# A change to a kernel

A Trainium2 kernel in Tile. Each change is traced through the code before it is run; then its result is given, and at the end why.

## The inputs

From the reference program:

~~~python
kernel_name = 'mk_recurrent_d2_jaxref_r8_8e7c6c'
~~~

The reference program's inputs, by name, type and shape:

~~~text
L0_attn_x: float32 [1, 2048, 128]
L0_attn_Wq: float32 [128, 128]
L0_attn_bq: float32 [128]
L0_attn_Wk: float32 [128, 128]
L0_attn_bk: float32 [128]
L0_attn_Wv: float32 [128, 128]
L0_attn_bv: float32 [128]
L0_ffn_Wqkv: float32 [384, 128]
L0_ffn_bqkv: float32 [384]
L0_ffn_Wo: float32 [128, 128]
L0_ffn_bo: float32 [128]
L0_ffn_g1: float32 [128]
L0_ffn_be1: float32 [128]
L0_ffn_g2: float32 [128]
L0_ffn_be2: float32 [128]
L0_ffn_Wg: float32 [8, 128]
L0_ffn_W1: float32 [8, 128, 512]
L0_ffn_b1: float32 [8, 512]
L0_ffn_W2: float32 [8, 512, 128]
L0_ffn_b2: float32 [8, 128]
L1_attn_W_qkv: float32 [128, 384]
L1_attn_W_out: float32 [128, 128]
L1_ffn_g1: float32 [128]
L1_ffn_g2: float32 [128]
L1_ffn_Wq: float32 [128, 128]
L1_ffn_Wkc: float32 [32, 128]
L1_ffn_Wvc: float32 [32, 128]
L1_ffn_Wo: float32 [128, 128]
L1_ffn_Wr: float32 [8, 128]
L1_ffn_expert_bias: float32 [8]
L1_ffn_sW1: float32 [128, 128]
L1_ffn_sW2: float32 [128, 128]
L1_ffn_sW3: float32 [128, 128]
L1_ffn_eW1: float32 [8, 128, 128]
L1_ffn_eW2: float32 [8, 128, 128]
L1_ffn_eW3: float32 [8, 128, 128]
~~~

## The kernel

This version passes the check below.

~~~python
import math
from contextlib import ExitStack
import numpy as np
import concourse.bass as bass
import concourse.tile as tile
from concourse import mybir
from concourse.masks import make_identity
from concourse._compat import with_exitstack
F32 = mybir.dt.float32
F32R = mybir.dt.float32r
I32 = mybir.dt.int32
U8 = mybir.dt.uint8
AF = mybir.ActivationFunctionType
ALU = mybir.AluOpType
AX = mybir.AxisListType
PSUM = bass.MemoryType.PSUM
P = 128
T = 2048
NT = T // P
G = 4
NG = NT // G
GW = G * P
E = 8
FC = 4
H0 = 4
DK = P // H0
H1 = 16
HD = P // H1
CS = 64
NC = T // CS
GC = GW // CS
KR = 3 * DK + 2
NS = NT + E - 1
SLOTS = NS * P
WROW = 2 * FC * P + FC + P
NEG = -1.0e38
PACKS = {
    "gate0": [("wv", P), ("woT", P), ("wgT", E), ("bv", 1), ("g1", 1), ("be1", 1)],
    "attn0": [("wqT", P), ("wkT", P), ("wvT", P), ("bq", 1), ("bk", 1)],
    "layer1": [
        ("wqkv", 3 * P), ("wout", P), ("wqT", P), ("wkcT", 3 * DK), ("wvcT", DK), ("woT", P),
        ("wrT", E), ("eb", E), ("g1", 1), ("g2", 1),
    ],
}
ROWS = [("bo", P), ("g1", P), ("be1", P), ("g2", P), ("be2", P), ("bv", P)]
@with_exitstack
def two_layers(ctx: ExitStack, tc: tile.TileContext, a: dict, out: bass.AP):
    nc = tc.nc
    consts = ctx.enter_context(tc.tile_pool(name="consts", bufs=1))
    weights = ctx.enter_context(tc.tile_pool(name="weights", bufs=1))
    keep = ctx.enter_context(tc.tile_pool(name="keep", bufs=1))
    small = ctx.enter_context(tc.tile_pool(name="small", bufs=4))
    dram = ctx.enter_context(tc.tile_pool(name="dram", bufs=1, space=bass.MemoryType.DRAM))
    pss = ctx.enter_context(ExitStack())
    ps_s = pss.enter_context(tc.tile_pool(name="ps_s", bufs=2, space=PSUM))
    ps_t = pss.enter_context(tc.tile_pool(name="ps_t", bufs=2, space=PSUM))
    ps_o = pss.enter_context(tc.tile_pool(name="ps_o", bufs=2, space=PSUM))
    xs = keep.tile([P, NT, P], F32, tag="xs", name="xs")
    x_in = a["x"].rearrange("(n p) d -> p n d", p=P)
    def load_x(g):
        sl = slice(g * G, (g + 1) * G)
        nc.sync.dma_start(xs[:, sl, :], x_in[:, sl, :])
    l0s = ExitStack()
    l0 = l0s.enter_context(tc.tile_pool(name="l0", bufs=1))
    def pack(name, eng, pool):
        parts = PACKS[name]
        t = pool.tile([P, sum(w for _, w in parts)], F32, tag=name, name=name)
        eng.dma_start(t, a[name])
        lo = 0
        out = {}
        for part, w in parts:
            out[part] = t[:, lo : lo + w]
            lo += w
        return out
    load_x(0)
    wg0 = pack("gate0", nc.scalar, l0)
    load_x(1)
    rows_t = l0.tile([P, sum(w for _, w in ROWS)], F32, tag="rows", name="rows")
    nc.scalar.dma_start(rows_t, a["rows"].partition_broadcast(P))
    rows, lo = {}, 0
    for name, w in ROWS:
        rows[name] = rows_t[:, lo : lo + w]
        lo += w
    load_x(2)
    wa0 = pack("attn0", nc.scalar, l0)
    load_x(3)
    ident = consts.tile([P, P], F32, tag="ident", name="ident")
    make_identity(nc, ident)
    sorted_in = dram.tile([SLOTS, P], F32, tag="sorted_in", name="sorted_in")
    sorted_out = dram.tile([SLOTS, P], F32, tag="sorted_out", name="sorted_out")
    zero = consts.tile([P, P], F32, tag="zero", name="zero")
    nc.vector.memset(zero, 0.0)
    nc.sync.dma_start(
        sorted_in.rearrange("(n p) d -> p n d", p=P), zero.unsqueeze(1).to_broadcast([P, NS, P])
    )
    causal = consts.tile([P, P], F32, tag="causal", name="causal")
    nc.gpsimd.memset(causal, 0.0)
    nc.gpsimd.affine_select(
        out=causal, in_=causal, compare_op=ALU.is_ge, fill=NEG, base=0,
        pattern=[[-1, P]], channel_multiplier=1,
    )
    before_t = consts.tile([P, P], F32, tag="before_t", name="before_t")
    nc.gpsimd.memset(before_t, 1.0)
    nc.gpsimd.affine_select(
        out=before_t, in_=before_t, compare_op=ALU.is_gt, fill=0.0, base=0,
        pattern=[[1, P]], channel_multiplier=-1,
    )
    ones_t = consts.tile([P, P], F32, tag="ones_t", name="ones_t")
    nc.vector.memset(ones_t, 1.0)
    rev = consts.tile([P, E], F32, tag="rev", name="rev")
    for e in range(E):
        nc.gpsimd.memset(rev[:, e : e + 1], float(E - e))
    part_i = consts.tile([P, 1], I32, tag="part_i", name="part_i")
    part_f = consts.tile([P, 1], F32, tag="part_f", name="part_f")
    nc.gpsimd.iota(part_i, pattern=[[0, 1]], base=0, channel_multiplier=1)
    nc.vector.tensor_copy(part_f, part_i)
    first_i = consts.tile([P, NS], I32, tag="first_i", name="first_i")
    first_f = consts.tile([P, NS], F32, tag="first_f", name="first_f")
    nc.gpsimd.iota(first_i, pattern=[[P, NS]], base=0, channel_multiplier=0)
    nc.vector.tensor_copy(first_f, first_i)
    def evac(i, dst, src):
        if i % 2 == 0:
            nc.vector.tensor_copy(dst, src)
        else:
            nc.scalar.copy(dst, src)
    def moments(src, tiles, name):
        mv = small.tile([P, len(tiles), 2], F32, tag="mv", name=f"mv_{name}", bufs=6)
        for i, n in enumerate(tiles):
            st = small.tile([P, 6], F32, tag="st", name=f"st_{name}_{n}")
            nc.vector.bn_stats(st, src[:, n, :])
            nc.vector.bn_aggr(mv[:, i, :], st)
        return mv
    def rsqrt(v, eps, name):
        shape = [P, v.shape[1]]
        ve = small.tile(shape, F32, tag="rs_ve", name=f"ve_{name}")
        vh = small.tile(shape, F32, tag="rs_vh", name=f"vh_{name}")
        t = small.tile(shape, F32, tag="rs_t", name=f"t_{name}")
        r = small.tile(shape, F32, tag="rs_r", name=f"r_{name}", bufs=6)
        nc.vector.tensor_scalar(ve, v, eps, None, ALU.add)
        nc.vector.tensor_scalar(vh, ve, -0.5, None, ALU.mult)
        nc.vector.tensor_scalar(
            r.bitcast(I32), ve.bitcast(I32), -0.5, float(0x5F3759DF), ALU.mult, ALU.add
        )
        for _ in range(3):
            nc.vector.tensor_tensor(t, r, r, ALU.mult)
            nc.vector.tensor_tensor(t, t, vh, ALU.mult)
            nc.vector.scalar_tensor_tensor(r, t, 1.5, r, ALU.add, ALU.mult)
        return r
    def normalize(dst, src, g, eps, name):
        tiles = list(range(g * G, (g + 1) * G))
        mv = moments(src, tiles, f"{name}_{g}")
        r = rsqrt(mv[:, :, 1], eps, f"{name}_{g}")
        mr = small.tile([P, G], F32, tag="mr", name=f"mr_{name}_{g}", bufs=6)
        nc.vector.scalar_tensor_tensor(mr, mv[:, :, 0], -1.0, r, ALU.mult, ALU.mult)
        for i, n in enumerate(tiles):
            nc.gpsimd.tensor_scalar(
                dst[:, n, :], src[:, n, :], r[:, i : i + 1], mr[:, i : i + 1], ALU.mult, ALU.add
            )
        return mv, r
    def transpose_group(src, g, name):
        tp = ps_t.tile([P, GW], F32, tag="tp", name=f"tp_{name}_{g}")
        for j in range(G):
            nc.tensor.transpose(tp[:, j * P : (j + 1) * P], src[:, g * G + j, :], ident)
        return tp
    def project(w, rhs, name, m=P):
        ps = ps_o.tile([P, GW], F32, tag="po", name=name)
        nc.tensor.matmul(ps[:m, :], lhsT=w, rhs=rhs, start=True, stop=True)
        return ps
    def project_tokens(lhs, w, g, width, name):
        ps = ps_o.tile([P, GW], F32, tag="po", name=name)
        for j in range(G):
            n = g * G + j
            nc.tensor.matmul(
                ps[:, j * width : (j + 1) * width], lhsT=lhs[:, n * P : (n + 1) * P], rhs=w,
                start=True, stop=True,
            )
        return ps[:, : G * width].rearrange("p (j w) -> p j w", j=G)
    def spread(row, shape=(P, G, P)):
        return row.unsqueeze(1).to_broadcast(list(shape))
    def first_of_largest(v, pool, name, nt=NT):
        mx = pool.tile([P, nt], F32, tag=f"fl_mx{nt}", name=f"flm_{name}", bufs=2)
        oh = pool.tile([P, nt, E], F32, tag=f"fl_oh{nt}", name=f"flo_{name}", bufs=2)
        cm = pool.tile([P, nt], F32, tag=f"fl_cm{nt}", name=f"flc_{name}", bufs=2)
        whole = [P, nt, E]
        nc.vector.tensor_reduce(mx, v, AX.X, ALU.max)
        nc.vector.tensor_tensor(oh, v, mx.unsqueeze(2).to_broadcast(whole), ALU.is_equal)
        nc.vector.tensor_tensor(oh, oh, rev.unsqueeze(1).to_broadcast(whole), ALU.mult)
        nc.vector.tensor_reduce(cm, oh, AX.X, ALU.max)
        nc.vector.tensor_tensor(oh, oh, cm.unsqueeze(2).to_broadcast(whole), ALU.is_equal)
        return mx, oh
    def gate_stream(z, s, g):
        sl = slice(g * G, (g + 1) * G)
        th = l0.tile([P, G, P], F32, tag="th", name=f"th_{z.name}_{g}", bufs=2)
        nc.scalar.activation(th, z[:, sl, :], AF.Tanh, scale=0.5)
        nc.vector.scalar_tensor_tensor(th, th, 1.0, z[:, sl, :], ALU.add, ALU.mult)
        nc.vector.scalar_tensor_tensor(th, th, 0.5, s[:, sl, :], ALU.mult, ALU.mult)
        nc.vector.tensor_tensor(xs[:, sl, :], xs[:, sl, :], th, ALU.add)
    wf = l0.tile([P, P], F32, tag="wf", name="wf")
    bf_r = l0.tile([P, P], F32, tag="bf_r", name="bf_r")
    bv_b = l0.tile([P, P], F32, tag="bv_b", name="bv_b")
    ps = ps_o.tile([P, GW], F32, tag="po", name="wf_ps")
    nc.tensor.matmul(ps[:, :P], lhsT=wg0["wv"], rhs=wg0["woT"], start=True, stop=True)
    nc.vector.tensor_tensor(wf, ps[:, :P], ident, ALU.add)
    nc.vector.tensor_copy(bv_b, wg0["bv"].to_broadcast([P, P]))
    ps = ps_o.tile([P, GW], F32, tag="po", name="bf_ps")
    nc.tensor.matmul(ps[:, :P], lhsT=bv_b, rhs=wg0["woT"], start=True, stop=True)
    nc.vector.tensor_tensor(bf_r, ps[:, :P], rows["bo"], ALU.add)
    xn = l0.tile([P, NT, P], F32, tag="xn", name="xn0")
    xnT = l0.tile([P, T], F32, tag="xnT", name="xnT0")
    y = l0.tile([P, NT, P], F32, tag="y", name="y0")
    yT = l0.tile([P, T], F32, tag="yT", name="yT0")
    lg = l0.tile([P, NT, E], F32, tag="lg", name="lg0")
    qT = l0.tile([P, T], F32, tag="qT", name="qT0")
    kT = l0.tile([P, T], F32, tag="kT", name="kT0")
    val = l0.tile([P, NT, P + 1], F32, tag="val", name="val0")
    s0 = l0.tile([P, NT, P], F32, tag="s0", name="s0")
    nc.vector.memset(val[:, :, P : P + 1], 1.0)
    def f_x(g):
        normalize(xn, xs, g, 1e-5, "x0")
    def f_xt(g):
        cols = slice(g * GW, (g + 1) * GW)
        nc.scalar.copy(xnT[:, cols], transpose_group(xn, g, "xn0"))
        ps = project_tokens(xnT, wf, g, P, f"y0_{g}")
        nc.vector.tensor_tensor(y[:, g * G : (g + 1) * G, :], ps, spread(bf_r), ALU.add)
    def f_qkv(g):
        cols = slice(g * GW, (g + 1) * GW)
        ps = project(wa0["wqT"], xnT[:, cols], f"q0_{g}")
        nc.vector.tensor_scalar(
            qT[:, cols], ps, wa0["bq"], 1.0 / math.sqrt(P), ALU.add, ALU.mult
        )
        ps = project(wa0["wkT"], xnT[:, cols], f"k0_{g}")
        nc.scalar.activation(kT[:, cols], ps, AF.Identity, bias=wa0["bk"])
        ps = project_tokens(xnT, wa0["wvT"], g, P, f"v0_{g}")
        nc.scalar.copy(val[:, g * G : (g + 1) * G, 0:P], ps)
    def f_y(g):
        normalize(y, y, g, 1e-5, "y0")
    def f_yt(g):
        cols = slice(g * GW, (g + 1) * GW)
        tp = transpose_group(y, g, "y0")
        nc.scalar.activation(
            yT[:, cols], tp, AF.Identity, bias=wg0["be1"], scale=wg0["g1"]
        )
        ps = project_tokens(yT, wg0["wgT"], g, E, f"lg0_{g}")
        nc.vector.tensor_copy(lg[:, g * G : (g + 1) * G, :], ps)
    for s in range(NG + 3):
        for lag, f in ((3, f_yt), (2, f_y), (1, f_xt), (2, f_qkv), (0, f_x)):
            if 0 <= s - lag < NG:
                f(s - lag)
    _, sel = first_of_largest(lg, l0, "g0")
    sel2 = sel.rearrange("p n e -> p (n e)")
    ahead = ps_o.tile([P, GW], F32, tag="po", name="ahead")
    nc.tensor.matmul(ahead[:, :P], lhsT=before_t, rhs=sel2, start=True, stop=True)
    count = ps_o.tile([P, GW], F32, tag="po", name="count")
    nc.tensor.matmul(count[:, :P], lhsT=ones_t, rhs=sel.rearrange("p n e -> p e n"), start=True, stop=True)
    cum = l0.tile([P, E * NT + 1], F32, tag="cum", name="cum")
    nc.vector.memset(cum[:, 0:1], 0.0)
    nc.vector.tensor_tensor_scan(
        cum[:, 1:], ones_t, count[:, :P], 0.0, ALU.mult, ALU.add
    )
    lo_e = cum[:, 0 : E * NT].rearrange("p (e n) -> p e n", e=E)[:, :, 0]
    hi_e = cum[:, 1:].rearrange("p (e n) -> p e n", e=E)[:, :, NT - 1]
    room = small.tile([P, E], F32, tag="room", name="room")
    nc.vector.tensor_tensor(room, hi_e, lo_e, ALU.subtract)
    nc.vector.tensor_scalar(room, room, 1.0 / P, 127.0 / 256.0, ALU.mult, ALU.add)
    nc.vector.tensor_scalar(room, room, 8388608.0, None, ALU.add)
    nc.vector.tensor_scalar(room, room, 8388608.0, float(P), ALU.subtract, ALU.mult)
    ends = small.tile([P, E], F32, tag="ends", name="ends")
    nc.vector.tensor_tensor_scan(ends, ones_t[:, :E], room, 0.0, ALU.mult, ALU.add)
    shift = small.tile([P, E], F32, tag="shift", name="shift")
    nc.vector.tensor_tensor(shift, ends, room, ALU.subtract)
    nc.vector.tensor_tensor(shift, shift, lo_e, ALU.subtract)
    whole = [P, NT, E]
    place = l0.tile(whole, F32, tag="place", name="place")
    nc.vector.tensor_tensor(
        place, ahead[:, :P].rearrange("p (n e) -> p n e", e=E),
        cum[:, 0 : E * NT].rearrange("p (e n) -> p n e", e=E), ALU.add,
    )
    nc.vector.tensor_tensor(place, place, shift.unsqueeze(1).to_broadcast(whole), ALU.add)
    nc.vector.tensor_tensor(place, place, sel, ALU.mult)
    slot = l0.tile([P, NT], I32, tag="slot", name="slot")
    slot_f = small.tile([P, NT], F32, tag="slot_f", name="slot_f")
    nc.vector.tensor_reduce(slot_f, place, AX.X, ALU.add)
    nc.vector.tensor_copy(slot, slot_f)
    for n in range(NT):
        ins = nc.gpsimd.indirect_dma_start(
            out=sorted_in[:, :], out_offset=bass.IndirectOffsetOnAxis(ap=slot[:, n : n + 1], axis=0),
            in_=y[:, n, :], in_offset=None,
        )
        tc.declare_no_dep(ins.ins, group="scatter", reason="rows of their own")
        tc.add_to_no_dep_group("scatter", ins.ins)
    owner = l0.tile([P, NS, E], F32, tag="owner", name="owner")
    nc.vector.tensor_tensor(
        owner, ends.unsqueeze(1).to_broadcast([P, NS, E]),
        first_f.unsqueeze(2).to_broadcast([P, NS, E]), ALU.is_le,
    )
    owned = small.tile([P, NS], F32, tag="owned", name="owned")
    nc.vector.tensor_reduce(owned, owner, AX.X, ALU.add)
    nc.vector.tensor_scalar(owned, owned, float(E - 1), float(P), ALU.min, ALU.mult)
    wrow = l0.tile([P, NS], I32, tag="wrow", name="wrow")
    nc.vector.tensor_scalar(wrow, owned, part_f, None, ALU.add)
    def causal_scores(n):
        width = (n + 1) * P
        q = qT[:, n * P : (n + 1) * P]
        halves = [(lo, min(lo + 1024, width)) for lo in range(0, width, 1024)]
        mx = small.tile([P, 2], F32, tag="mx", name=f"mx{n}")
        pr = l0.tile([P, T], F32, tag="probs", name=f"probs{n}", bufs=2)
        held = []
        for i, (lo, hi) in enumerate(halves):
            s = ps_s.tile([P, 1024], F32, tag="s", name=f"s{n}_{i}")
            for c in range(lo, hi, 512):
                ce = min(c + 512, hi)
                nc.tensor.matmul(
                    s[:, c - lo : ce - lo], lhsT=q, rhs=kT[:, c:ce], start=True, stop=True
                )
            if hi == width:
                d = s[:, hi - lo - P : hi - lo]
                nc.vector.tensor_tensor(d, d, causal, ALU.add)
            nc.vector.tensor_reduce(
                mx[:, i : i + 1], s[:, : hi - lo], AX.X, ALU.max, negate=len(halves) == 1
            )
            held.append((lo, hi, s))
        neg = mx[:, 0:1]
        if len(halves) == 2:
            neg = small.tile([P, 1], F32, tag="neg", name=f"neg{n}")
            nc.vector.tensor_reduce(neg, mx, AX.X, ALU.max, negate=True)
        for lo, hi, s in held:
            nc.scalar.activation(pr[:, lo:hi], s[:, : hi - lo], AF.Exp, bias=neg)
        return pr
    def causal_close(n, pr):
        nk = n + 1
        po = ps_o.tile([P, GW], F32, tag="po", name=f"av{n}")
        blocks = [list(range(lo, min(lo + G, nk))) for lo in range(0, nk, G)]
        def turn(i):
            tp = ps_t.tile([P, GW], F32, tag="tp", name=f"pt{n}_{i}")
            for j, k in enumerate(blocks[i]):
                nc.tensor.transpose(
                    tp[:, j * P : (j + 1) * P], pr[:, k * P : (k + 1) * P], ident
                )
            pt = l0.tile([P, GW], F32, tag="pt", name=f"pts{n}_{i}", bufs=3)
            w = len(blocks[i]) * P
            evac(i, pt[:, :w], tp[:, :w])
            return pt
        turned = turn(0)
        for i, ks in enumerate(blocks):
            pt = turned
            if i + 1 < len(blocks):
                turned = turn(i + 1)
            yield
            for j, k in enumerate(ks):
                nc.tensor.matmul(
                    po[:, : P + 1], lhsT=pt[:, j * P : (j + 1) * P], rhs=val[:, k, :],
                    start=k == 0, stop=k == nk - 1,
                )
        rec = small.tile([P, 1], F32, tag="rec", name=f"rec{n}")
        nc.vector.reciprocal(rec, po[:, P : P + 1])
        nc.vector.scalar_tensor_tensor(
            s0[:, n, :], po[:, :P], rec, rows["bv"], ALU.mult, ALU.add
        )
    def causal_rows(tiles):
        before = None
        for n in tiles:
            pr = causal_scores(n)
            yield
            if before is not None:
                yield from causal_close(*before)
            before = (n, pr)
        yield from causal_close(*before)
    y2 = l0.tile([P, NT, P], F32, tag="y2", name="y2")
    wts, xts, hts, outs = {}, {}, {}, {}
    def expert_weights(t):
        w = l0.tile([P, WROW], F32, tag="wt", name=f"wt{t}", bufs=4)
        nc.gpsimd.indirect_dma_start(
            out=w, out_offset=None, in_=a["f0_experts"],
            in_offset=bass.IndirectOffsetOnAxis(ap=wrow[:, t : t + 1], axis=0),
        )
        wts[t] = w
    def expert_rows(t):
        k = min(G, NS - t)
        xr = l0.tile([P, G, P], F32, tag="xr", name=f"xr{t}", bufs=2)
        nc.sync.dma_start(
            xr[:, :k, :],
            sorted_in[t * P : (t + k) * P, :].rearrange("(n p) d -> p n d", p=P),
        )
        return xr, k
    def expert_turn(t, xr, k):
        tp = ps_t.tile([P, GW], F32, tag="tp", name=f"xt{t}")
        for j in range(k):
            nc.tensor.transpose(tp[:, j * P : (j + 1) * P], xr[:, j, :], ident)
        xt = l0.tile([P, GW], F32, tag="xt", name=f"xts{t}", bufs=2)
        nc.vector.tensor_scalar(
            xt[:, : k * P], tp[:, : k * P], wg0["g1"], wg0["be1"], ALU.mult, ALU.add
        )
        for j in range(k):
            xts[t + j] = xt[:, j * P : (j + 1) * P]
    def expert_first(t):
        w = wts[t]
        ps = ps_s.tile([P, 1024], F32, tag="s", name=f"eh{t}")
        ht = l0.tile([P, FC, P], F32, tag="ht", name=f"ht{t}", bufs=2)
        for f in range(FC):
            nc.tensor.matmul(
                ps[:, f * P : (f + 1) * P], lhsT=w[:, f * P : (f + 1) * P], rhs=xts[t],
                start=True, stop=True,
            )
        for f in range(FC):
            bias = w[:, 2 * FC * P + f : 2 * FC * P + f + 1]
            if f % 2 == 0:
                nc.scalar.activation(ht[:, f, :], ps[:, f * P : (f + 1) * P], AF.Relu, bias=bias)
            else:
                nc.vector.tensor_scalar(
                    ht[:, f, :], ps[:, f * P : (f + 1) * P], bias, 0.0, ALU.add, ALU.max
                )
        hts[t] = ht
    def expert_second(t):
        w, ht = wts.pop(t), hts.pop(t)
        ps = ps_o.tile([P, GW], F32, tag="po", name=f"eo{t}")
        for f in range(FC):
            nc.tensor.matmul(
                ps[:, :P], lhsT=ht[:, f, :], rhs=w[:, (FC + f) * P : (FC + f + 1) * P],
                start=f == 0, stop=f == FC - 1,
            )
        if t % G == 0:
            outs[t // G] = l0.tile([P, G, P], F32, tag="eo", name=f"eos{t}", bufs=2)
        o = outs[t // G]
        nc.vector.tensor_tensor(o[:, t % G, :], ps[:, :P], w[:, 2 * FC * P + FC :], ALU.add)
        if t % G == G - 1 or t == NS - 1:
            lo, k = t - t % G, t % G + 1
            nc.sync.dma_start(
                sorted_out[lo * P : (lo + k) * P, :].rearrange("(n p) d -> p n d", p=P),
                o[:, :k, :],
            )
    for t in range(3):
        expert_weights(t)
    rowsx = expert_rows(0)
    for _ in causal_rows(range(10)):
        pass
    for t in range(NS + 1):
        if t < NS:
            if t % G == 0:
                expert_turn(t, *rowsx)
                if t + G < NS:
                    rowsx = expert_rows(t + G)
            if t + 3 < NS:
                expert_weights(t + 3)
            expert_first(t)
        if t >= 1:
            expert_second(t - 1)
    moe = l0.tile([P, NT, P], F32, tag="xn", name="moe")
    for n in range(NT):
        nc.gpsimd.indirect_dma_start(
            out=moe[:, n, :], out_offset=None, in_=sorted_out[:, :],
            in_offset=bass.IndirectOffsetOnAxis(ap=slot[:, n : n + 1], axis=0),
        )
    for g in range(NG):
        sl = slice(g * G, (g + 1) * G)
        nc.vector.tensor_tensor(y2[:, sl, :], y[:, sl, :], spread(rows["g1"]), ALU.mult)
        nc.vector.tensor_tensor(y2[:, sl, :], y2[:, sl, :], spread(rows["be1"]), ALU.add)
    for _ in causal_rows(range(10, NT)):
        pass
    for g in range(NG):
        sl = slice(g * G, (g + 1) * G)
        nc.vector.tensor_tensor(moe[:, sl, :], moe[:, sl, :], y2[:, sl, :], ALU.add)
        normalize(moe, moe, g, 1e-5, "z0")
        nc.vector.tensor_tensor(moe[:, sl, :], moe[:, sl, :], spread(rows["g2"]), ALU.mult)
        nc.vector.tensor_tensor(moe[:, sl, :], moe[:, sl, :], spread(rows["be2"]), ALU.add)
        gate_stream(moe, s0, g)
    l0s.close()
    wl1 = pack("layer1", nc.sync, weights)
    wqkv1, wout1 = wl1["wqkv"], wl1["wout"]
    f1_wqT, f1_wkc, f1_wvcT, f1_woT = wl1["wqT"], wl1["wkcT"], wl1["wvcT"], wl1["woT"]
    f1_g1, f1_g2, f1_wrT = wl1["g1"], wl1["g2"], wl1["wrT"]
    pss.close()
    xn = keep.tile([P, NT, P], F32, tag="xn1", name="xn1")
    s1 = keep.tile([P, NT, P], F32, tag="s1", name="s1")
    comb = keep.tile([P, NT, E], F32, tag="comb", name="comb")
    nx2T = {}
    at = ExitStack()
    f1 = at.enter_context(tc.tile_pool(name="f1", bufs=1))
    a1 = at.enter_context(tc.tile_pool(name="a1", bufs=1))
    ps_pk = at.enter_context(tc.tile_pool(name="ps_pk", bufs=2, space=PSUM))
    ps_st = at.enter_context(tc.tile_pool(name="ps_st", bufs=2, space=PSUM))
    ps_av = at.enter_context(tc.tile_pool(name="ps_av", bufs=1, space=PSUM))
    ps_ck = at.enter_context(tc.tile_pool(name="ps_ck", bufs=2, space=PSUM))
    def bank(name, pool=None, tag="ck"):
        return (pool or ps_ck).tile([P, GW], F32, tag=tag, name=name)
    def flip(dst, src, tag, name, pool=None, scale=None, i=0):
        tp = bank(f"tp_{name}", pool, tag)
        for j in range(G):
            nc.tensor.transpose(tp[:, j * P : (j + 1) * P], src[:, j, :], ident)
        if scale is not None:
            nc.vector.tensor_scalar(dst, tp, scale, None, ALU.mult)
        else:
            evac(i, dst, tp)
    def onto_tokens(ps, lhs, w, width):
        for j in range(G):
            nc.tensor.matmul(
                ps[:, j * width : (j + 1) * width], lhsT=lhs[:, j * P : (j + 1) * P], rhs=w,
                start=True, stop=True,
            )
        return ps[:, : G * width].rearrange("p (j w) -> p j w", j=G)
    xnT = {}
    qs = f1.tile([KR, NG, H0, GW], F32R, tag="qs", name="qs")
    ks = f1.tile([KR, T], F32R, tag="ks", name="ks")
    nc.gpsimd.memset(ks[3 * DK :, :].bitcast(F32), 1.0)
    val = f1.tile([P, NT, DK], F32, tag="val", name="val2")
    ones = ones_t[:, :DK]
    scale = 1.0 / math.sqrt(DK)
    for g in range(NG):
        cols = slice(g * GW, (g + 1) * GW)
        tiles = slice(g * G, (g + 1) * G)
        mv, r = normalize(xn, xs, g, 1e-5, "x1")
        ms = small.tile([P, G], F32, tag="ms", name=f"ms_r1_{g}")
        nc.vector.tensor_tensor(ms, r, r, ALU.mult)
        nc.vector.tensor_tensor(ms, ms, mv[:, :, 1], ALU.mult)
        r = rsqrt(ms, 1e-6, f"r1_{g}")
        nx = f1.tile([P, G, P], F32, tag="nx", name=f"nx_{g}", bufs=2)
        for j in range(G):
            nc.gpsimd.tensor_scalar(
                nx[:, j, :], xn[:, g * G + j, :], r[:, j : j + 1], 0.0, ALU.mult, ALU.add
            )
        nxT = f1.tile([P, GW], F32, tag="nxT", name=f"nxT_{g}", bufs=2)
        flip(nxT, nx, "st", f"nx_{g}", ps_st, scale=f1_g1)
        xnT[g] = keep.tile([P, GW], F32, tag="xT", name=f"xnT1_{g}", bufs=NG + 1)
        flip(xnT[g], xn[:, tiles, :], "ck", f"xn1_{g}", i=1)
        ps = bank(f"q2_{g}", ps_pk, "pk")
        nc.tensor.matmul(ps, lhsT=f1_wqT, rhs=nxT, start=True, stop=True)
        qh = f1.tile([P, GW], F32R, tag="qh", name=f"qh_{g}", bufs=2)
        ql = f1.tile([P, GW], F32R, tag="ql", name=f"ql_{g}", bufs=2)
        nc.scalar.mul(qh, ps, scale)
        nc.vector.scalar_tensor_tensor(ql, ps, scale, qh.bitcast(F32), ALU.mult, ALU.subtract)
        for h in range(H0):
            part = slice(h * DK, (h + 1) * DK)
            for i, t in enumerate((qh, qh, ql)):
                nc.sync.dma_start(
                    qs[i * DK : (i + 1) * DK, g, h, :].bitcast(F32), t[part, :].bitcast(F32)
                )
        ps = bank(f"k2_{g}", ps_pk, "pk")
        nc.tensor.matmul(ps[: 3 * DK, :], lhsT=f1_wkc, rhs=nxT, start=True, stop=True)
        nc.scalar.copy(ks[: 3 * DK, cols], ps[: 3 * DK, :])
        low = slice(DK, 2 * DK)
        nc.vector.tensor_tensor(ks[low, cols], ps[low, :], ks[low, cols].bitcast(F32), ALU.subtract)
        nc.scalar.copy(val[:, tiles, :], onto_tokens(bank(f"v2_{g}"), nxT, f1_wvcT, DK))
    hmask = a1.tile([P, H1], F32, tag="hmask", name="hmask")
    sel1 = a1.tile([GC, GW], F32, tag="sel1", name="sel1")
    for m, pattern, cm, w in (
        (hmask, [[-HD, H1]], 1, HD),
        (sel1, [[1, GW]], -CS, CS),
    ):
        nc.gpsimd.memset(m, 1.0)
        nc.gpsimd.affine_select(
            out=m, in_=m, compare_op=ALU.is_ge, fill=0.0, base=0,
            pattern=pattern, channel_multiplier=cm,
        )
        nc.gpsimd.affine_select(
            out=m, in_=m, compare_op=ALU.is_ge, fill=0.0, base=w - 1,
            pattern=[[-pattern[0][0], pattern[0][1]]], channel_multiplier=-cm,
        )
    late_f = a1.tile([P, CS], F32, tag="late_f", name="late_f")
    late = a1.tile([P, CS], U8, tag="late", name="late")
    nc.gpsimd.memset(late_f, 1.0)
    for c in range(2):
        v = late_f[c * CS : (c + 1) * CS, :]
        nc.gpsimd.affine_select(
            out=v, in_=v, compare_op=ALU.is_gt, fill=0.0, base=0,
            pattern=[[1, CS]], channel_multiplier=-1,
        )
    nc.vector.tensor_copy(late, late_f)
    masked = a1.tile([P, 1], F32, tag="masked", name="masked")
    nc.gpsimd.memset(masked, -65000.0)
    vbs = []
    for b in range(2):
        vb = a1.tile([P, GC, H1 // 2, 2, HD + 1], F32, tag=f"vb{b}", name=f"vb{b}")
        nc.gpsimd.memset(vb, 0.0)
        for i in range(2):
            nc.gpsimd.memset(vb[i * CS : (i + 1) * CS, :, :, i, HD : HD + 1], 1.0)
        vbs.append(vb)
    cumk = a1.tile([P, NC + 1], F32, tag="cumk", name="cumk")
    cumv = a1.tile([P, NC + 1], F32, tag="cumv", name="cumv")
    nc.vector.memset(cumk[:, 0:1], 0.0)
    nc.vector.memset(cumv[:, 0:1], 0.0)
    whole = [P, H1 // 2, CS]
    def chunk_group(g):
        c0 = g * GC
        qT = a1.tile([P, GW], F32, tag="qT", name=f"qT1_{g}", bufs=2)
        kT = a1.tile([P, GW], F32, tag="kT", name=f"kT1_{g}", bufs=2)
        ps = bank(f"q1_{g}")
        nc.tensor.matmul(ps, lhsT=wqkv1[:, 0:P], rhs=xnT[g], start=True, stop=True)
        nc.scalar.mul(qT, ps, HD**-0.5)
        yield
        ps = bank(f"k1_{g}")
        nc.tensor.matmul(ps, lhsT=wqkv1[:, P : 2 * P], rhs=xnT[g], start=True, stop=True)
        nc.scalar.copy(kT, ps)
        m = small.tile([P, 2, GC], F32, tag="cm", name=f"cm{g}", bufs=2)
        nc.vector.tensor_reduce(m[:, 0, :], kT.rearrange("p (c k) -> p c k", k=CS), AX.X, ALU.add)
        yield
        ps = bank(f"v1_{g}")
        nc.tensor.matmul(ps, lhsT=wqkv1[:, 2 * P : 3 * P], rhs=xnT[g], start=True, stop=True)
        nc.vector.tensor_reduce(m[:, 1, :], ps.rearrange("p (c k) -> p c k", k=CS), AX.X, ALU.add)
        nc.vector.tensor_scalar(m, m, 1.0 / CS, None, ALU.mult)
        for i, cum in enumerate((cumk, cumv)):
            nc.vector.tensor_tensor_scan(
                cum[:, c0 + 1 : c0 + GC + 1], ones_t[:, :GC], m[:, i, :], cum[:, c0 : c0 + 1],
                ALU.mult, ALU.add,
            )
        ck = a1.tile([P, GC, H1], F32, tag="ckm", name=f"ckm{g}", bufs=2)
        nc.vector.tensor_tensor(
            ck, cumk[:, c0 : c0 + GC].unsqueeze(2).to_broadcast([P, GC, H1]),
            hmask.unsqueeze(1).to_broadcast([P, GC, H1]), ALU.mult,
        )
        yield
        vb = vbs[g % 2]
        for b in range(2):
            ps = ps_ck.tile([P, G, H1 // 2, 2, HD], F32, tag="ck", name=f"vv_{g}_{b}")
            for c in range(G):
                t = (b * G + c) * CS
                for i in range(2):
                    nc.tensor.matmul(
                        ps[i * CS : (i + 1) * CS, c], lhsT=xnT[g][:, t : t + CS],
                        rhs=wqkv1[:, 2 * P : 3 * P], start=True, stop=True,
                    )
            for i in range(2):
                half = slice(i * CS, (i + 1) * CS)
                nc.scalar.copy(vb[half, b * G : (b + 1) * G, :, i, 0:HD], ps[half, :, :, i, :])
            yield
        tp = bank(f"tp_cv{g}")
        nc.tensor.transpose(tp[:GC, :P], cumv[:, c0 : c0 + GC], ident)
        cv = a1.tile([GC, P], F32, tag="cv", name=f"cv{g}", bufs=2)
        nc.vector.tensor_scalar(cv, tp[:GC, :P], 0.5, None, ALU.mult)
        yield
        return qT, kT, vb, ck, cv
    def chunk_scores(n, have):
        qT, kT = have[0], have[1]
        prs, kxs = [], []
        for i in range(2):
            c = (2 * n + i) % GC
            kx = a1.tile([P, H1, CS], F32, tag="kx", name=f"kx{n}_{i}", bufs=3)
            nc.gpsimd.tensor_tensor(
                kx, kT[:, c * CS : (c + 1) * CS].unsqueeze(1).to_broadcast([P, H1, CS]),
                hmask.unsqueeze(2).to_broadcast([P, H1, CS]), ALU.mult,
            )
            kxs.append(kx)
        for b in range(2):
            s = ps_ck.tile(whole, F32, tag="ck", name=f"ls{n}_{b}")
            for i in range(2):
                c = (2 * n + i) % GC
                nc.tensor.matmul(
                    s[i * CS : (i + 1) * CS], lhsT=qT[:, c * CS : (c + 1) * CS],
                    rhs=kxs[i][:, b * 8 : (b + 1) * 8, :], start=True, stop=True,
                )
            nc.vector.copy_predicated(
                s, late.unsqueeze(1).to_broadcast(whole), masked.unsqueeze(2).to_broadcast(whole)
            )
            mx = small.tile([P, H1 // 2], F32, tag="lmx", name=f"lmx{n}_{b}")
            nc.vector.tensor_reduce(mx, s, AX.X, ALU.max, negate=True)
            pr = a1.tile(whole, F32, tag="lp", name=f"lp{n}_{b}", bufs=4)
            for h in range(H1 // 2):
                nc.scalar.activation(pr[:, h, :], s[:, h, :], AF.Exp, bias=mx[:, h : h + 1])
            prs.append(pr)
            yield
        return prs
    def chunk_close(n, prs, have):
        qT, _, vb, ck, cv = have
        pts = []
        for b in range(2):
            tp = ps_ck.tile([P, G, P], F32, tag="ck", name=f"ltp{n}_{b}")
            for j in range(G):
                nc.tensor.transpose(tp[:, j, :], prs[b][:, 2 * j : 2 * j + 2, :], ident)
            pt = a1.tile([P, G, P], F32, tag="lpt", name=f"lpt{n}_{b}", bufs=3)
            nc.scalar.copy(pt, tp)
            pts.append(pt)
            yield
        no = H1 * (HD + 1)
        po = bank(f"lo{n}")
        for i in range(2):
            c = (2 * n + i) % GC
            half = slice(i * CS, (i + 1) * CS)
            for hp in range(H1 // 2):
                w = 2 * (HD + 1)
                nc.tensor.matmul(
                    po[half, hp * w : (hp + 1) * w], lhsT=pts[hp // G][:, hp % G, half],
                    rhs=vb[:, c, hp], start=True, stop=True,
                )
            nc.tensor.matmul(
                po[half, no : no + H1], lhsT=qT[:, c * CS : (c + 1) * CS], rhs=ck[:, c, :],
                start=True, stop=True,
            )
        nc.tensor.matmul(
            po[:, no + H1 : no + H1 + P], lhsT=sel1[:, n % G * P : (n % G + 1) * P], rhs=cv,
            start=True, stop=True,
        )
        loc = po[:, :no].rearrange("p (h w) -> p h w", h=H1)
        rec = small.tile([P, H1], F32, tag="lrec", name=f"lrec{n}")
        sg = small.tile([P, H1], F32, tag="lsg", name=f"lsg{n}")
        nc.vector.reciprocal(rec, loc[:, :, HD])
        nc.scalar.activation(sg, po[:, no : no + H1], AF.Tanh, scale=0.5)
        nc.vector.tensor_scalar(sg, sg, 0.5, 0.5, ALU.mult, ALU.add)
        heads = [P, H1, HD]
        o = s1[:, n, :].rearrange("p (h d) -> p h d", h=H1)
        cr = small.tile(heads, F32, tag="lcr", name=f"lcr{n}")
        nc.vector.tensor_tensor(
            o, loc[:, :, 0:HD], rec.unsqueeze(2).to_broadcast(heads), ALU.mult
        )
        nc.vector.tensor_tensor(
            cr, po[:, no + H1 : no + H1 + P].rearrange("p (h d) -> p h d", h=H1),
            sg.unsqueeze(2).to_broadcast(heads), ALU.mult,
        )
        nc.gpsimd.tensor_tensor(o, o, cr, ALU.add)
        yield
    def chunk_out(g):
        tiles = slice(g * G, (g + 1) * G)
        oT1 = a1.tile([P, GW], F32, tag="oT1", name=f"oT1_{g}")
        flip(oT1, s1[:, tiles, :], "ck", f"o1_{g}", i=1)
        yield
        nc.scalar.copy(s1[:, tiles, :], onto_tokens(bank(f"s1_{g}"), oT1, wout1, P))
        yield
    def chunked():
        before = None
        for g in range(NG):
            have = yield from chunk_group(g)
            for n in range(g * G, (g + 1) * G):
                prs = yield from chunk_scores(n, have)
                if before is not None:
                    yield from chunk_close(*before)
                    if before[0] % G == G - 1:
                        yield from chunk_out(before[0] // G)
                before = (n, prs, have)
        yield from chunk_close(*before)
        yield from chunk_out(NG - 1)
    def peaks(b):
        mx = small.tile([P, H0, G, NG], F32, tag="mx2", name=f"mx2_{b}", bufs=2)
        for h in range(H0):
            for j in range(G):
                q = qs[: 3 * DK, b, h, j * P : (j + 1) * P]
                for i in range(NG):
                    s = bank(f"pk{b}_{h}_{j}_{i}", ps_pk, "pk")
                    nc.tensor.matmul(
                        s, lhsT=q, rhs=ks[: 3 * DK, i * GW : (i + 1) * GW], start=True, stop=True
                    )
                    nc.vector.tensor_reduce(mx[:, h, j, i : i + 1], s, AX.X, ALU.max)
                    yield
        neg = small.tile([P, H0, G], F32, tag="neg2", name=f"neg2_{b}", bufs=2)
        nhl = small.tile([P, 2, H0 * G], F32R, tag="nhl", name=f"nhl_{b}", bufs=2)
        nc.vector.tensor_reduce(neg, mx, AX.X, ALU.max, negate=True)
        neg = neg.rearrange("p h j -> p (h j)")
        nc.vector.tensor_copy(nhl[:, 0, :], neg)
        nc.vector.tensor_tensor(nhl[:, 1, :], neg, nhl[:, 0, :].bitcast(F32), ALU.subtract)
        yield
        tp = bank(f"tp_n{b}", ps_pk, "pk")
        rows = 2 * H0 * G
        nc.tensor.transpose(
            tp[:rows, :P], nhl.rearrange("p i r -> p (i r)").bitcast(F32), ident
        )
        nt = small.tile([rows, P], F32R, tag="nt", name=f"nt_{b}", bufs=2)
        nc.vector.tensor_copy(nt, tp[:rows, :P])
        nc.sync.dma_start(
            qs[3 * DK :, b, :, :].rearrange("i h (j q) -> i (h j) q", q=P).bitcast(F32),
            nt.bitcast(F32),
        )
    steps = [(b, k) for b in range(NG) for k in range(NT)]
    exs, boths, accs, oTs = {}, {}, {}, {}
    def scores_of(i, h):
        b, k = steps[i]
        if h == 0:
            exs[i] = f1.tile([P, H0, GW], F32, tag="ex", name=f"ex{b}_{k}", bufs=3)
        s = bank(f"st{b}_{k}_{h}", ps_st, "st")
        nc.tensor.matmul(
            s, lhsT=ks[:, k * P : (k + 1) * P], rhs=qs[:, b, h, :], start=True, stop=True
        )
        nc.scalar.activation(exs[i][:, h, :], s, AF.Exp)
    def values_of(i):
        b, k = steps[i]
        if k == 0:
            accs[b] = [bank(f"{t}{b}", ps_av, t) for t in ("av2", "to2")]
        for h in range(H0):
            nc.tensor.matmul(
                accs[b][0][h * DK : (h + 1) * DK, :], lhsT=val[:, k, :], rhs=exs[i][:, h, :],
                start=k == 0, stop=k == NT - 1,
            )
        if k % 2 == 1:
            one, two = exs.pop(i - 1), exs.pop(i)
            boths[i] = []
            for h in (0, 2):
                both = f1.tile([P, 2, GW], F32, tag="both", name=f"both{b}_{k}_{h}", bufs=3)
                nc.gpsimd.tensor_tensor(both, one[:, h : h + 2], two[:, h : h + 2], ALU.add)
                boths[i].append(both)
    def totals_of(i):
        b, k = steps[i]
        both = boths.pop(i)
        for h in range(H0):
            nc.tensor.matmul(
                accs[b][1][h * DK : (h + 1) * DK, :], lhsT=ones, rhs=both[h // 2][:, h % 2, :],
                start=k == 1, stop=k == NT - 1,
            )
        if k == NT - 1:
            av, to = accs.pop(b)
            o = f1.tile([P, GW], F32, tag="oT", name=f"oT2_{b}", bufs=2)
            nc.vector.tensor_copy(o, av)
            rec = f1.tile([P, GW], F32, tag="rec2", name=f"rec2_{b}")
            nc.vector.reciprocal(rec, to)
            nc.vector.tensor_tensor(o, o, rec, ALU.mult)
            oTs[b] = o
    def first_two(g, lg):
        each = [P, G, E]
        m0 = small.tile([P, G], F32, tag="m0", name=f"m0_{g}")
        nc.vector.tensor_reduce(m0, lg, AX.X, ALU.max)
        nc.vector.tensor_tensor(lg, lg, m0.unsqueeze(2).to_broadcast(each), ALU.subtract)
        nc.scalar.activation(lg, lg, AF.Exp)
        nc.vector.tensor_reduce(m0, lg, AX.X, ALU.add)
        nc.vector.reciprocal(m0, m0)
        nc.vector.tensor_tensor(lg, lg, m0.unsqueeze(2).to_broadcast(each), ALU.mult)
        p1, oh1 = first_of_largest(lg, small, f"r1_{g}", G)
        nc.vector.scalar_tensor_tensor(lg, oh1, -4.0, lg, ALU.mult, ALU.add)
        p2, oh2 = first_of_largest(lg, small, f"r2_{g}", G)
        e2 = small.tile([P, G], F32, tag="e2", name=f"e2_{g}")
        c1 = small.tile([P, G], F32, tag="c1", name=f"c1_{g}")
        nc.vector.tensor_tensor(e2, p2, p1, ALU.subtract)
        nc.scalar.activation(e2, e2, AF.Exp)
        nc.vector.tensor_scalar(c1, e2, 1.0, None, ALU.add)
        nc.vector.reciprocal(c1, c1)
        nc.vector.tensor_tensor(e2, e2, c1, ALU.mult)
        nc.vector.tensor_tensor(oh1, oh1, c1.unsqueeze(2).to_broadcast(each), ALU.mult)
        nc.vector.tensor_tensor(oh2, oh2, e2.unsqueeze(2).to_broadcast(each), ALU.mult)
        nc.vector.tensor_tensor(comb[:, g * G : (g + 1) * G, :], oh1, oh2, ALU.add)
    def route(g):
        sl = slice(g * G, (g + 1) * G)
        ps = onto_tokens(bank(f"ao2_{g}"), oTs.pop(g), f1_woT, P)
        nc.vector.tensor_tensor(xn[:, sl, :], ps, xn[:, sl, :], ALU.add)
        yield
        mv = moments(xn, list(range(g * G, (g + 1) * G)), f"r2_{g}")
        ms = small.tile([P, G], F32, tag="ms", name=f"ms_r2_{g}")
        nc.vector.tensor_tensor(ms, mv[:, :, 0], mv[:, :, 0], ALU.mult)
        nc.vector.tensor_tensor(ms, ms, mv[:, :, 1], ALU.add)
        r = rsqrt(ms, 1e-6, f"r2_{g}")
        nx = f1.tile([P, G, P], F32, tag="nx", name=f"nx2_{g}", bufs=2)
        for j in range(G):
            nc.vector.tensor_scalar(
                nx[:, j, :], xn[:, g * G + j, :], r[:, j : j + 1], None, ALU.mult
            )
        yield
        nx2T[g] = keep.tile([P, GW], F32, tag="xT", name=f"nx2T_{g}", bufs=NG + 1)
        flip(nx2T[g], nx, "ck", f"nx2_{g}", scale=f1_g2)
        yield
        ps = onto_tokens(bank(f"lg1_{g}"), nx2T[g], f1_wrT, E)
        lg = small.tile([P, G, E], F32, tag="lg1", name=f"lg1s_{g}")
        nc.vector.tensor_tensor(lg, ps, spread(wl1["eb"], (P, G, E)), ALU.add)
        yield
        first_two(g, lg)
        yield
    def turns(gen, n):
        for _ in range(n):
            if next(gen, "end") == "end":
                break
    ck = chunked()
    pk = peaks(0)
    for _ in range(NG * H0 * G + 2):
        turns(pk, 1)
        turns(ck, 1)
    ta = iter(())
    for i in range(len(steps) + 4):
        if i < len(steps):
            b, k = steps[i]
            if k == 0 and b + 1 < NG:
                pk = peaks(b + 1)
            for h in range(H0):
                scores_of(i, h)
                if h == 1 or h == 3:
                    turns(pk, 2 + (k % 4 == 0))
                    turns(ck, 1)
        if 0 <= i - 1 < len(steps):
            values_of(i - 1)
        if 0 <= i - 4 < len(steps) and steps[i - 4][1] % 2 == 1:
            totals_of(i - 4)
            if steps[i - 4][1] == NT - 1:
                ta = route(steps[i - 4][0])
        if i < len(steps):
            turns(ta, 1)
    turns(ck, 1000)
    turns(ta, 100)
    at.close()
    mo = ctx.enter_context(tc.tile_pool(name="mo", bufs=3))
    f1_w = mo.tile([P, E + 1, 3, P], F32, tag="f1_w", name="f1_w", bufs=1)
    for lo in range(0, E + 1, 3):
        nc.sync.dma_start(f1_w[:, lo : lo + 3], a["f1_experts"][:, lo : lo + 3])
    ps_gu = ctx.enter_context(tc.tile_pool(name="ps_gu", bufs=2, space=PSUM))
    ps_eo = ctx.enter_context(tc.tile_pool(name="ps_eo", bufs=4, space=PSUM))
    def second1(e, g, hT):
        ps = onto_tokens(bank(f"eo1_{e}_{g}", ps_eo, "eo1"), hT, f1_w[:, e, 2, :], P)
        if e == 0:
            sl = slice(g * G, (g + 1) * G)
            nc.vector.tensor_tensor(xn[:, sl, :], ps, xn[:, sl, :], ALU.add)
            return
        for j in range(G):
            n = g * G + j
            nc.vector.scalar_tensor_tensor(
                xn[:, n, :], ps[:, j, :], comb[:, n, e - 1 : e], xn[:, n, :], ALU.mult, ALU.add
            )
    def finish_group(g):
        sl = slice(g * G, (g + 1) * G)
        nc.scalar.activation(xn[:, sl, :], xn[:, sl, :], AF.Silu)
        nc.vector.tensor_tensor(xn[:, sl, :], xn[:, sl, :], s1[:, sl, :], ALU.mult)
        nc.vector.tensor_tensor(xs[:, sl, :], xs[:, sl, :], xn[:, sl, :], ALU.add)
        nc.sync.dma_start(out.rearrange("(n p) d -> p n d", p=P)[:, sl, :], xs[:, sl, :])
    before = None
    for g in range(NG):
        for e in range(E + 1):
            ps = ps_gu.tile([P, 2, GW], F32, tag="gu", name=f"gu_{e}_{g}")
            for i in range(2):
                nc.tensor.matmul(
                    ps[:, i, :], lhsT=f1_w[:, e, i, :], rhs=nx2T[g], start=True, stop=True
                )
            hT = mo.tile([P, GW], F32, tag="h1", name=f"h1_{e}_{g}")
            nc.scalar.activation(hT, ps[:, 0, :], AF.Silu)
            nc.vector.tensor_tensor(hT, ps[:, 1, :], hT, ALU.mult)
            if before is not None:
                second1(*before)
                if before[0] == E:
                    finish_group(before[1])
            before = (e, g, hT)
    second1(*before)
    finish_group(NG - 1)
def _layout(d):
    col = lambda b: b.reshape(P, 1)
    f0 = {k[7:]: v for k, v in d.items() if k.startswith("L0_ffn_")}
    f1 = {k[7:]: v for k, v in d.items() if k.startswith("L1_ffn_")}
    a0 = {k[8:]: v for k, v in d.items() if k.startswith("L0_attn_")}
    parts = {
        "gate0": {
            "wv": f0["Wqkv"][2 * P : 3 * P], "woT": f0["Wo"].T, "wgT": f0["Wg"].T,
            "bv": col(f0["bqkv"][2 * P : 3 * P]), "g1": col(f0["g1"]), "be1": col(f0["be1"]),
        },
        "attn0": {
            "wqT": a0["Wq"].T, "wkT": a0["Wk"].T, "wvT": a0["Wv"].T,
            "bq": col(a0["bq"]), "bk": col(a0["bk"]),
        },
        "layer1": {
            "wqkv": d["L1_attn_W_qkv"], "wout": d["L1_attn_W_out"], "wqT": f1["Wq"].T,
            "wkcT": np.concatenate([f1["Wkc"].T] * 3, axis=1), "wvcT": f1["Wvc"].T,
            "woT": f1["Wo"].T, "wrT": f1["Wr"].T, "eb": np.broadcast_to(f1["expert_bias"], (P, E)),
            "g1": col(f1["g1"]), "g2": col(f1["g2"]),
        },
    }
    out = {
        name: np.concatenate([parts[name][part] for part, _ in widths], axis=1)
        for name, widths in PACKS.items()
    }
    rows = {
        "bo": f0["bo"], "g1": f0["g1"], "be1": f0["be1"], "g2": f0["g2"], "be2": f0["be2"],
        "bv": a0["bv"],
    }
    out["rows"] = np.concatenate([rows[name] for name, _ in ROWS])
    out["x"] = a0["x"].reshape(T, P)
    out["f0_experts"] = np.concatenate(
        [
            f0["W1"],
            f0["W2"].reshape(E, FC, P, P).transpose(0, 2, 1, 3).reshape(E, P, FC * P),
            f0["b1"].reshape(E, FC, P).transpose(0, 2, 1),
            np.broadcast_to(f0["b2"][:, None, :], (E, P, P)),
        ],
        axis=2,
    ).reshape(E * P, WROW)
    out["f1_experts"] = np.stack(
        [
            np.concatenate([f1[f"sW{i}"].T[:, None, :], f1[f"eW{i}"].transpose(2, 0, 1)], axis=1)
            for i in (1, 3, 2)
        ],
        axis=2,
    )
    return {name: np.ascontiguousarray(v) for name, v in out.items()}
def kernel(**inputs):
    import concourse.bacc as bacc
    from concourse.bass_utils import run_bass_kernel_spmd
    arrays = _layout({name: np.asarray(v) for name, v in inputs.items()})
    nc = bacc.Bacc("TRN2", target_bir_lowering=False, num_devices=1)
    aps = {
        name: nc.dram_tensor(
            f"in_{name}_dram", v.shape, mybir.dt.from_np(v.dtype), kind="ExternalInput"
        ).ap()
        for name, v in arrays.items()
    }
    out = nc.dram_tensor("out_0_dram", (T, P), F32, kind="ExternalOutput").ap()
    with tile.TileContext(nc) as tc:
        two_layers(tc, aps, out)
    r = run_bass_kernel_spmd(
        nc, [{f"in_{name}_dram": v for name, v in arrays.items()}], core_ids=[0]
    )
    return r.results[0]["out_0_dram"].reshape(1, T, P)
~~~

## The check

Each version is built for the chip and then run in the instruction-level simulator with its race detector on. The run must end, and the outputs must be finite and agree with the reference within bounds. A version can fail by a data race, a semaphore race, a deadlock, NaN or inf, wrong values, a read of memory that it has not written, or a refusal by the build. The simulator fills memory that was never written with NaN and refuses most reads of bytes that still belong to an earlier tile. Tile gives a tile its slot at its first write; tiles of one tag take their slots in the order in which the code first writes them, while other ready work may be reordered; a deadlock over slots is found when the kernel is built.

## Change 1, to the kernel above

~~~diff
--- before.py
+++ after.py
@@ -756,48 +756,48 @@
             nt.bitcast(F32),
         )
     steps = [(b, k) for b in range(NG) for k in range(NT)]
-    exs, boths, accs, oTs = {}, {}, {}, {}
+    exs, boths, accs, sums, oTs = {}, {}, {}, {}, {}
     def scores_of(i, h):
         b, k = steps[i]
-        if h == 0:
-            exs[i] = f1.tile([P, H0, GW], F32, tag="ex", name=f"ex{b}_{k}", bufs=3)
+        if h % 2 == 0:
+            exs[i, h // 2] = f1.tile([P, 2, GW], F32, tag="ex", name=f"ex{b}_{k}_{h}", bufs=7)
         s = bank(f"st{b}_{k}_{h}", ps_st, "st")
         nc.tensor.matmul(
             s, lhsT=ks[:, k * P : (k + 1) * P], rhs=qs[:, b, h, :], start=True, stop=True
         )
-        nc.scalar.activation(exs[i][:, h, :], s, AF.Exp)
+        nc.scalar.activation(exs[i, h // 2][:, h % 2, :], s, AF.Exp)
     def values_of(i):
         b, k = steps[i]
         if k == 0:
-            accs[b] = [bank(f"{t}{b}", ps_av, t) for t in ("av2", "to2")]
+            accs[b] = bank(f"av2{b}", ps_av, "av2")
         for h in range(H0):
             nc.tensor.matmul(
-                accs[b][0][h * DK : (h + 1) * DK, :], lhsT=val[:, k, :], rhs=exs[i][:, h, :],
+                accs[b][h * DK : (h + 1) * DK, :], lhsT=val[:, k, :], rhs=exs[i, h // 2][:, h % 2, :],
                 start=k == 0, stop=k == NT - 1,
             )
+        if k == NT - 1:
+            oTs[b] = f1.tile([P, GW], F32, tag="oT", name=f"oT2_{b}", bufs=2)
+            nc.vector.tensor_copy(oTs[b], accs.pop(b))
         if k % 2 == 1:
-            one, two = exs.pop(i - 1), exs.pop(i)
             boths[i] = []
-            for h in (0, 2):
-                both = f1.tile([P, 2, GW], F32, tag="both", name=f"both{b}_{k}_{h}", bufs=3)
-                nc.gpsimd.tensor_tensor(both, one[:, h : h + 2], two[:, h : h + 2], ALU.add)
+            for h in range(2):
+                both = f1.tile([P, 2, GW], F32, tag="both", name=f"both{b}_{k}_{h}", bufs=4)
+                nc.gpsimd.tensor_tensor(both, exs.pop((i - 1, h)), exs.pop((i, h)), ALU.add)
                 boths[i].append(both)
     def totals_of(i):
         b, k = steps[i]
         both = boths.pop(i)
+        if k == 1:
+            sums[b] = bank(f"to2{b}", ps_av, "to2")
         for h in range(H0):
             nc.tensor.matmul(
-                accs[b][1][h * DK : (h + 1) * DK, :], lhsT=ones, rhs=both[h // 2][:, h % 2, :],
+                sums[b][h * DK : (h + 1) * DK, :], lhsT=ones, rhs=both[h // 2][:, h % 2, :],
                 start=k == 1, stop=k == NT - 1,
             )
         if k == NT - 1:
-            av, to = accs.pop(b)
-            o = f1.tile([P, GW], F32, tag="oT", name=f"oT2_{b}", bufs=2)
-            nc.vector.tensor_copy(o, av)
             rec = f1.tile([P, GW], F32, tag="rec2", name=f"rec2_{b}")
-            nc.vector.reciprocal(rec, to)
-            nc.vector.tensor_tensor(o, o, rec, ALU.mult)
-            oTs[b] = o
+            nc.vector.reciprocal(rec, sums.pop(b))
+            nc.vector.tensor_tensor(oTs[b], oTs[b], rec, ALU.mult)
     def first_two(g, lg):
         each = [P, G, E]
         m0 = small.tile([P, G], F32, tag="m0", name=f"m0_{g}")
@@ -849,32 +849,33 @@
         for _ in range(n):
             if next(gen, "end") == "end":
                 break
-    ck = chunked()
-    pk = peaks(0)
-    for _ in range(NG * H0 * G + 2):
-        turns(pk, 1)
-        turns(ck, 1)
-    ta = iter(())
-    for i in range(len(steps) + 4):
-        if i < len(steps):
-            b, k = steps[i]
-            if k == 0 and b + 1 < NG:
-                pk = peaks(b + 1)
-            for h in range(H0):
-                scores_of(i, h)
-                if h == 1 or h == 3:
-                    turns(pk, 2 + (k % 4 == 0))
-                    turns(ck, 1)
-        if 0 <= i - 1 < len(steps):
-            values_of(i - 1)
-        if 0 <= i - 4 < len(steps) and steps[i - 4][1] % 2 == 1:
-            totals_of(i - 4)
-            if steps[i - 4][1] == NT - 1:
-                ta = route(steps[i - 4][0])
-        if i < len(steps):
-            turns(ta, 1)
-    turns(ck, 1000)
-    turns(ta, 100)
+    with tc.manual_schedule():
+        ck = chunked()
+        pk = peaks(0)
+        for _ in range(NG * H0 * G + 2):
+            turns(pk, 1)
+            turns(ck, 1)
+        ta = iter(())
+        for i in range(len(steps) + 3):
+            if i < len(steps):
+                b, k = steps[i]
+                if k == 0 and b + 1 < NG:
+                    pk = peaks(b + 1)
+                for h in range(H0):
+                    scores_of(i, h)
+                    if h == 1 or h == 3:
+                        turns(pk, 2 + (k % 4 == 0))
+                        turns(ck, 1)
+            if 0 <= i - 1 < len(steps):
+                values_of(i - 1)
+            if 0 <= i - 3 < len(steps) and steps[i - 3][1] % 2 == 1:
+                totals_of(i - 3)
+                if steps[i - 3][1] == NT - 1:
+                    ta = route(steps[i - 3][0])
+            if i < len(steps):
+                turns(ta, 1)
+        turns(ck, 1000)
+        turns(ta, 100)
     at.close()
     mo = ctx.enter_context(tc.tile_pool(name="mo", bufs=3))
     f1_w = mo.tile([P, E + 1, 3, P], F32, tag="f1_w", name="f1_w", bufs=1)
~~~

### Trace

1. The diff, hunk by hunk.
 - A dict `sums` is added beside `accs`.
 - `scores_of`: tag `ex` goes from three [P,4,512] tiles to seven [P,2,512] tiles, keyed `(i, h // 2)`.
 - `values_of`: `accs[b]` is now only the `av2` bank. The copy of it into `oTs[b]` moves here, at k=15. Tag `both` goes from 3 slots to 4, and the add reads whole half tiles.
 - `totals_of`: bank `to2` is first used at k=1. The reciprocal and multiply stay here, in place on `oTs[b]`.
 - The driver sits inside `tc.manual_schedule()`. The lag of `totals_of` drops from 4 to 3, and the loop bound from +4 to +3.

2. Keys of `exs`. `scores_of(i, 0)` makes (i,0), which h=0 and h=1 write at planes 0 and 1. `scores_of(i, 2)` makes (i,1) for h=2 and h=3. `values_of` reads `exs[i, h // 2][:, h % 2, :]`, the same mapping. The add at odd k pops (i-1,h) and (i,h) for h in 0,1, after all value matmuls of both steps are issued in the code. `both[h // 2][:, h % 2, :]` in `totals_of` then holds head h. Every plane is written by its `Exp` before any read.

3. What printed code says about `manual_schedule`: its body is not printed. The strict reading is that the block keeps code order. Under that reading, does any tile need a slot whose release lies later in the code? Each tag needs a live count.

4. Tag `ex`, 7 slots. Trip 0 allocates 2 (live 2). Trip 1: 2 more (live 4), then `values_of(0)` frees none. Trip 2: 2 more (live 6), then `values_of(1)` adds pairs and frees 4 (live 2). Trip 3: live 4. Trip 4: live 6, then back to 2. The last pair, steps 62 and 63, is freed by `values_of(63)` in trip 64. The peak is 6, so one slot is spare.

5. Tag `both`, 4 slots. `values_of(1)` in trip 2 makes two. `values_of(3)` in trip 4 makes two more, live 4, and `totals_of(1)` follows in that same trip (4-3=1). `values_of(5)` in trip 6 therefore finds two released slots. A middle trip, 34, makes those of step 33 while those of step 31 are live, then closes 31. Exactly 4 are needed and 4 exist. The last, step 63, is made in trip 64 and read in trip 66; `range(67)` includes 66.

6. Accumulator banks. `av2`: first written by `values_of` at k=0 (trips 1, 17, 33, 49), copied out at k=15 (trips 16, 32, 48, 64). The copy of group b comes before the first matmul of b+1 in code. `to2`: first written by `totals_of` with k=1 in trip 4, read by the reciprocal at k=15 in trip 18. The next group's k=1, step 17, is trip 20. One slot each is enough. The four heads lie in four 32-partition quadrants, and the Trainium skill's PSUM page puts the `first_mm` clear at bank × written quadrants, so each head's start touches only its own quadrant.

7. `oTs[b]`: written in trip 16, multiplied in trip 18, and `route(0)` is created only after that multiply is issued. Its `oTs.pop` runs on the first turn of `ta`. For b=3, trip 66 creates `route(3)` and `turns(ta, 100)` drains it. Two slots cover b and b+1.

8. PSUM banks shared across generators in code order. Does any generator yield while holding a `ck`, `pk` or `st` bank? `peaks` reduces each `pk` bank before its yield. `chunk_scores` finishes its eight `Exp` reads before the yield; `chunk_close` copies `tp` before yielding and consumes `po` entirely in one turn. `chunk_group` and `route` evacuate each bank before yielding. `st` is read by the next `Exp`. Bank total: pk 2, st 2, av 2, ck 2, making 8.

9. Other tags in code order. `lp`: scores of n+1 run before close of n, so 2+2=4, bufs 4. `kx`: 2 of 3. `lpt`: 2 of 3. `qT`, `ckm`, `cv`: group g+1 opens with g's last tile unclosed, 2 of 2; `kT`: 1 of 2. `fl_oh4`: `oh1` and `oh2`, 2 of 2. `xT`: four `xnT` plus `nx2T[0]` fill 5. `nx2T[1]` needs `xnT[0]`, whose last reader is in `chunk_group(0)`, within the first 66 turns. `nx2T[2]` and `nx2T[3]` follow in trips 50 and later. The chunk generator yields about 112 times; 66 plus two per trip ends it near trip 23.

10. Peak rows before use. `peaks(0)` needs 64+1 yields plus a tail, 66 turns: NG·H0·G+2 = 66. Later blocks receive 12·4+4·6=72 turns in 16 trips. So the DMA into `qs[3 * DK :, b]` precedes every score matmul of b in code, and Tile adds the wait.

11. Space. `ex` grows from 24576 to 28672 and `both` from 12288 to 16384, +8192 bytes, so a sum is due.
 - `keep`: 3·8192+512+5·2048 = 35328. `consts`: 5·512+32·3+96·2 = 2848. `weights`: 914·4=3656, padded 3680.
 - `small`, tag by tag at 32-byte padding: 8640.
 - `f1`: qs 32768, ks 8192, val 2048, nx/nxT/qh/ql 16384, ex 28672, both 16384, oT 4096, rec2 2048 = 110592.
 - `a1`: masks 2464, vb 9216, cum 320, qT/kT 8192, ckm/cv 2048, kx 12288, lp 8192, lpt 6144, oT1 2048 = 50912.
 - Total 212000. The Trainium skill's SBUF page gives about 208 KiB, 212992. The sum fits with under 1,000 bytes left; a small unseen reservation would have to exceed that.

12. Operands. The GpSimd add reads and writes SBUF only, as the PSUM rule demands. `tensor_copy` and `reciprocal` read one PSUM input each on VectorE. The multiply's operands are both SBUF from partition 0.

13. Weighing. Keys, bank lifetimes and slot counts close in code order. The riskiest new access is the third and fourth live `both` tiles, closed by `bufs=4` with `totals_of(i - 3)` in the same trip. The remaining doubts are the margin of under 1,000 bytes and the unprinted body of `manual_schedule`. The forecast is that the version passes.

Verdict before the run: it passes the check (chance of passing: 84 in 100).

### Result

The version passed the check.

## Why change 1 passed

A near version deadlocked:

~~~text
DeadlockException: Deadlock detected!
Tile both0_7_1_4104 (needed by I-4105, InstTensorTensor from kernel.py::782) is waiting for a slot of tag 'both' of pool 'f1' (bufs=3); all of that tag's slots are held by both0_5_0_3993, both0_5_1_3995, both0_7_0_4102.
If the tiles on a line above must be live at the same time, raise bufs= for their tag or give some of them another tag.
  line 980, in kernel: with tile.TileContext(nc) as tc:
~~~

From that version to this one (the hunks that bear on the fault; 2 others are left out):

~~~diff
--- before.py
+++ after.py
@@ -770,14 +770,17 @@
         b, k = steps[i]
         if k == 0:
-            accs[b] = [bank(f"{t}{b}", ps_av, t) for t in ("av2", "to2")]
+            accs[b] = bank(f"av2{b}", ps_av, "av2")
         for h in range(H0):
             nc.tensor.matmul(
-                accs[b][0][h * DK : (h + 1) * DK, :], lhsT=val[:, k, :], rhs=exs[i, h // 2][:, h % 2, :],
+                accs[b][h * DK : (h + 1) * DK, :], lhsT=val[:, k, :], rhs=exs[i, h // 2][:, h % 2, :],
                 start=k == 0, stop=k == NT - 1,
             )
+        if k == NT - 1:
+            oTs[b] = f1.tile([P, GW], F32, tag="oT", name=f"oT2_{b}", bufs=2)
+            nc.vector.tensor_copy(oTs[b], accs.pop(b))
         if k % 2 == 1:
             boths[i] = []
             for h in range(2):
-                both = f1.tile([P, 2, GW], F32, tag="both", name=f"both{b}_{k}_{h}", bufs=3)
+                both = f1.tile([P, 2, GW], F32, tag="both", name=f"both{b}_{k}_{h}", bufs=4)
                 nc.gpsimd.tensor_tensor(both, exs.pop((i - 1, h)), exs.pop((i, h)), ALU.add)
                 boths[i].append(both)
@@ -785,17 +788,15 @@
         b, k = steps[i]
         both = boths.pop(i)
+        if k == 1:
+            sums[b] = bank(f"to2{b}", ps_av, "to2")
         for h in range(H0):
             nc.tensor.matmul(
-                accs[b][1][h * DK : (h + 1) * DK, :], lhsT=ones, rhs=both[h // 2][:, h % 2, :],
+                sums[b][h * DK : (h + 1) * DK, :], lhsT=ones, rhs=both[h // 2][:, h % 2, :],
                 start=k == 1, stop=k == NT - 1,
             )
         if k == NT - 1:
-            av, to = accs.pop(b)
-            o = f1.tile([P, GW], F32, tag="oT", name=f"oT2_{b}", bufs=2)
-            nc.vector.tensor_copy(o, av)
             rec = f1.tile([P, GW], F32, tag="rec2", name=f"rec2_{b}")
-            nc.vector.reciprocal(rec, to)
-            nc.vector.tensor_tensor(o, o, rec, ALU.mult)
-            oTs[b] = o
+            nc.vector.reciprocal(rec, sums.pop(b))
+            nc.vector.tensor_tensor(oTs[b], oTs[b], rec, ALU.mult)
     def first_two(g, lg):
         each = [P, G, E]
@@ -868,8 +869,8 @@
             if 0 <= i - 1 < len(steps):
                 values_of(i - 1)
-            if 0 <= i - 4 < len(steps) and steps[i - 4][1] % 2 == 1:
-                totals_of(i - 4)
-                if steps[i - 4][1] == NT - 1:
-                    ta = route(steps[i - 4][0])
+            if 0 <= i - 3 < len(steps) and steps[i - 3][1] % 2 == 1:
+                totals_of(i - 3)
+                if steps[i - 3][1] == NT - 1:
+                    ta = route(steps[i - 3][0])
             if i < len(steps):
                 turns(ta, 1)
~~~

The place that the message names is tag `both`, under `tc.manual_schedule()`. In the passing version `values_of(7)` runs in trip 8 and takes the slots that `totals_of(3)` released in trip 6. `bufs=4` holds steps 5 and 7 together, and `totals_of(i - 3)` reads step 5 in the same trip.

The near version has `bufs=3` and `totals_of(i - 4)`. Its message shows `both0_5_0`, `both0_5_1` and `both0_7_0` holding all three slots while `both0_7_1` waits. The release, `totals_of(5)`, comes only in trip 9. The message does not name the rest of the cycle. Likely it is `chunk_scores(12)`: it begins on chunk turn 86, the last of trip 9. Its `kx` multiply queues on GpSimd behind the waiting add, and its matmul stands on TensorE ahead of `totals_of(5)`. Trip 5 has only turns 77 and 78, with no GpSimd work, which fits `both0_3_1` getting through.

The rule comes from the message: tiles live together need that many slots.

Moving the `av2` copy to k=15 closes a second place. With the copy left in `totals_of` (trip 19 at the near version's lag of 4), the first matmul of `values_of(16)` in trip 17 would likely wait on it for ever (not run). The kernel before the change had no manual schedule, so ready work could be reordered.

On a chip. No chip run of this version is shown, and a pass in the simulator leaves that open.

The trace in hindsight. The forecast was right. Step 5 decided it under the strict reading: "Exactly 4 are needed and 4 exist", with step 6 placing the `av2` copy in trip 16, before the matmuls of trip 17. The recount gives 6 live `ex` tiles, 66 `peaks` turns, 8 banks and 212000 bytes. Step 3 rested on the unprinted body of `manual_schedule`. The near run got past `both0_3_1`, which strict code order across engines would have stopped, so order held per engine is the likely reading; the step's closures hold under it too. The pass settles the doubt over the margin of under 1,000 bytes: the build found room.

To carry over. When a block is put under a manual schedule, count for each tag the tiles live until the code-order release, and check that no instruction ahead of that release on its engine waits for work queued behind the blocked tile.
